# Final context chunk of the projections: extra PSUM banks for the last key and value products, and the last key residual moved to VectorE

A Trainium2 kernel in raw Bass, reviewed for correctness before it was run.

## The reference

~~~python
import numpy as np
import jax
import jax.numpy as jnp
def _softmax(x, axis=-1):
    return jax.nn.softmax(x, axis=axis)
def _gelu(x):
    return jax.nn.gelu(x, approximate=True)
def _silu(x):
    return jax.nn.silu(x)
def _sigmoid(x):
    return jax.nn.sigmoid(x)
def _layernorm(x, axis=-1, eps=1e-05):
    m = jnp.mean(x, axis=axis, keepdims=True)
    v = jnp.var(x, axis=axis, keepdims=True)
    return (x - m) / jnp.sqrt(v + eps)
def _scatter_add(tgt, idx, src, axis=0):
    return tgt.at[idx].add(src)
def _segment_sum(src, seg, n):
    return jax.ops.segment_sum(src, seg, n)
kernel_name = 'mk_flamingo_gated_d1_seqx_r2_e78606'
def setup_inputs(seed: int=0):
    np.random.seed(seed)
    _w = jnp.asarray
    def _rec_inputs():
        import jax
        import jax.numpy as jnp
        _rk = jax.random.key(seed)
        x = -0.0005207 + 1.001 * jax.random.normal(jax.random.fold_in(_rk, 1), (2, 1024, 512), jnp.float32)
        _lenS = 1024 - jax.random.randint(jax.random.fold_in(_rk, 7), (2,), 0, max(1, 1024 // 4) + 1, jnp.int32)
        _lenS2 = 2048 - jax.random.randint(jax.random.fold_in(_rk, 8), (2,), 0, max(1, 2048 // 4) + 1, jnp.int32)
        _ctx_1024P = jax.random.normal(jax.random.fold_in(_rk, 11), (2, 16, 512), jnp.float32)
        _ctx_1024c = jax.random.dirichlet(jax.random.fold_in(_rk, 511), 0.3 * jnp.ones((16,), jnp.float32), (2, 2048))
        _ctx_1024t = jnp.einsum('bsk,bkd->bsd', _ctx_1024c, _ctx_1024P)
        _ctx_1024t = _ctx_1024t * jax.lax.rsqrt(jnp.mean(jnp.square(_ctx_1024t)) + 1e-12) * 0.953939
        ctx_1024 = -1.52775e-05 + 0.999936 * (_ctx_1024t + 0.3 * jax.random.normal(jax.random.fold_in(_rk, 611), (2, 2048, 512), jnp.float32))
        _g = jax.random.normal(jax.random.fold_in(_rk, 9001), (2, 1), jnp.float32)
        _g = jnp.sign(_g) * jnp.maximum(jnp.abs(_g), 1.0) + (_g == 0) * 1.0
        g_xattn = _g[0]
        g_ffn = _g[1]
        return (x, ctx_1024, g_xattn, g_ffn)
    x, ctx_1024, g_xattn, g_ffn = _rec_inputs()
    def _L0_xattn_setup():
        import jax, jax.numpy as jnp
        import numpy as np
        DIM = 512
        HEADS = 16
        DHEAD = 64
        INNER = HEADS * DHEAD
        EPS = 1e-05
        def layer_norm(x, g, b):
            mu = jnp.mean(x, axis=-1, keepdims=True)
            var = jnp.mean(jnp.square(x - mu), axis=-1, keepdims=True)
            return (x - mu) * jax.lax.rsqrt(var + EPS) * g + b
        def apply_rope(x, cos, sin):
            d2 = x.shape[-1] // 2
            x1, x2 = (x[..., :d2], x[..., d2:])
            return jnp.concatenate([x1 * cos - x2 * sin, x2 * cos + x1 * sin], axis=-1)
        key = jax.random.key(seed)
        ks = jax.random.split(key, 10)
        B, N, S = (8, 128, 2048)
        latents = jax.random.normal(ks[0], (B, N, DIM), dtype=jnp.float32)
        context = jax.random.normal(ks[1], (B, S, DIM), dtype=jnp.float32)
        cos = jax.random.uniform(ks[2], (S, DHEAD // 2), dtype=jnp.float32)
        sin = jax.random.uniform(ks[3], (S, DHEAD // 2), dtype=jnp.float32)
        init = lambda k, shp, fan_in: jax.random.normal(k, shp, dtype=jnp.float32) / np.sqrt(fan_in)
        return {'latents': latents, 'context': context, 'cos': cos, 'sin': sin, 'ln_lat_g': jnp.ones((DIM,), jnp.float32), 'ln_lat_b': jnp.zeros((DIM,), jnp.float32), 'ln_ctx_g': jnp.ones((DIM,), jnp.float32), 'ln_ctx_b': jnp.zeros((DIM,), jnp.float32), 'Wq': init(ks[4], (DIM, INNER), DIM), 'Wkv': init(ks[5], (DIM, 2 * INNER), DIM), 'Wo': init(ks[6], (INNER, DIM), INNER), 'bo': jnp.zeros((DIM,), jnp.float32)}
    _L0_xattn_all = _L0_xattn_setup()
    _L0_xattn_in = {k: v for k, v in _L0_xattn_all.items() if k in ('cos', 'sin', 'ln_lat_g', 'ln_lat_b', 'ln_ctx_g', 'ln_ctx_b', 'Wq', 'Wkv', 'Wo', 'bo')}
    del _L0_xattn_all
    def _L0_ffn_setup():
        import jax, jax.numpy as jnp
        import numpy as np
        INT8_MAX = 127.0
        def _absmax_scale(x, axes):
            amax = jnp.max(jnp.abs(x), axis=axes, keepdims=True)
            return jnp.maximum(amax, 1e-12) / INT8_MAX
        key = jax.random.key(seed)
        k1, k2 = jax.random.split(key)
        lhs = jax.random.normal(k1, (4, 4096, 512), dtype=jnp.float32)
        rhs = jax.random.normal(k2, (512, 512), dtype=jnp.float32)
        return {'lhs': lhs, 'rhs': rhs}
    _L0_ffn_all = _L0_ffn_setup()
    _L0_ffn_in = {k: v for k, v in _L0_ffn_all.items() if k in ('rhs',)}
    del _L0_ffn_all
    return {'x': x, 'ctx_1024': ctx_1024, 'g_xattn': g_xattn, 'g_ffn': g_ffn, 'L0_xattn_cos': _L0_xattn_in['cos'], 'L0_xattn_sin': _L0_xattn_in['sin'], 'L0_xattn_ln_lat_g': _L0_xattn_in['ln_lat_g'], 'L0_xattn_ln_lat_b': _L0_xattn_in['ln_lat_b'], 'L0_xattn_ln_ctx_g': _L0_xattn_in['ln_ctx_g'], 'L0_xattn_ln_ctx_b': _L0_xattn_in['ln_ctx_b'], 'L0_xattn_Wq': _L0_xattn_in['Wq'], 'L0_xattn_Wkv': _L0_xattn_in['Wkv'], 'L0_xattn_Wo': _L0_xattn_in['Wo'], 'L0_xattn_bo': _L0_xattn_in['bo'], 'L0_ffn_rhs': _L0_ffn_in['rhs']}
def reference(x, ctx_1024, g_xattn, g_ffn, L0_xattn_cos, L0_xattn_sin, L0_xattn_ln_lat_g, L0_xattn_ln_lat_b, L0_xattn_ln_ctx_g, L0_xattn_ln_ctx_b, L0_xattn_Wq, L0_xattn_Wkv, L0_xattn_Wo, L0_xattn_bo, L0_ffn_rhs):
    import jax
    import jax.numpy as jnp
    def _L0_xattn_ref(latents, context, cos, sin, ln_lat_g, ln_lat_b, ln_ctx_g, ln_ctx_b, Wq, Wkv, Wo, bo):
        import jax, jax.numpy as jnp
        import numpy as np
        DIM = 512
        HEADS = 16
        DHEAD = 64
        INNER = HEADS * DHEAD
        EPS = 1e-05
        def layer_norm(x, g, b):
            mu = jnp.mean(x, axis=-1, keepdims=True)
            var = jnp.mean(jnp.square(x - mu), axis=-1, keepdims=True)
            return (x - mu) * jax.lax.rsqrt(var + EPS) * g + b
        def apply_rope(x, cos, sin):
            d2 = x.shape[-1] // 2
            x1, x2 = (x[..., :d2], x[..., d2:])
            return jnp.concatenate([x1 * cos - x2 * sin, x2 * cos + x1 * sin], axis=-1)
        b, n, _ = latents.shape
        s = context.shape[1]
        lat = layer_norm(latents, ln_lat_g, ln_lat_b)
        ctx = layer_norm(context, ln_ctx_g, ln_ctx_b)
        q = (lat @ Wq).reshape(b, n, HEADS, DHEAD).transpose(0, 2, 1, 3)
        kv = ctx @ Wkv
        k, v = jnp.split(kv, 2, axis=-1)
        k = k.reshape(b, s, HEADS, DHEAD).transpose(0, 2, 1, 3)
        v = v.reshape(b, s, HEADS, DHEAD).transpose(0, 2, 1, 3)
        k = apply_rope(k, cos[None, None], sin[None, None])
        scale = DHEAD ** (-0.5)
        attn = jnp.einsum('bhnd,bhsd->bhns', q, k) * scale
        attn = jnp.clip(attn, -11.0, 11.0)
        attn = jax.nn.softmax(attn, axis=-1)
        out = jnp.einsum('bhns,bhsd->bhnd', attn, v)
        out = out.transpose(0, 2, 1, 3).reshape(b, n, INNER)
        return out @ Wo + bo
    def _L0_ffn_ref(lhs, rhs):
        import jax, jax.numpy as jnp
        import numpy as np
        INT8_MAX = 127.0
        def _absmax_scale(x, axes):
            amax = jnp.max(jnp.abs(x), axis=axes, keepdims=True)
            return jnp.maximum(amax, 1e-12) / INT8_MAX
        lhs_scale = _absmax_scale(lhs, (2,))
        rhs_scale = _absmax_scale(rhs, (0,))
        q_lhs = jnp.clip(jnp.round(lhs / lhs_scale), -INT8_MAX, INT8_MAX).astype(jnp.int8)
        q_rhs = jnp.clip(jnp.round(rhs / rhs_scale), -INT8_MAX, INT8_MAX).astype(jnp.int8)
        acc = jax.lax.dot_general(q_lhs, q_rhs, (((2,), (0,)), ((), ())), preferred_element_type=jnp.int32)
        return acc.astype(jnp.float32) * lhs_scale * rhs_scale
    x = x + jnp.tanh(g_xattn[0]) * _L0_xattn_ref(_layernorm(x, axis=-1), ctx_1024, L0_xattn_cos, L0_xattn_sin, L0_xattn_ln_lat_g, L0_xattn_ln_lat_b, L0_xattn_ln_ctx_g, L0_xattn_ln_ctx_b, L0_xattn_Wq, L0_xattn_Wkv, L0_xattn_Wo, L0_xattn_bo)
    x = x + jnp.tanh(g_ffn[0]) * _L0_ffn_ref(_layernorm(x, axis=-1), L0_ffn_rhs)
    return x
_drawn_inputs = setup_inputs
def setup_inputs(seed=0):
    import zlib
    import numpy as np
    out = dict(_drawn_inputs(seed))
    spreads = {'L0_xattn_ln_lat_g': (1.0, 0.6),
     'L0_xattn_ln_lat_b': (0.0, 0.544),
     'L0_xattn_ln_ctx_g': (1.0, 0.2),
     'L0_xattn_ln_ctx_b': (0.0, 0.1),
     'L0_xattn_bo': (0.0, 0.1)}
    factors = {'L0_xattn_cos': 6.205, 'L0_xattn_sin': 6.148}
    for name, (base, spread) in spreads.items():
        noise = np.random.default_rng([zlib.crc32(name.encode()), seed]).standard_normal(out[name].shape)
        drawn = base * np.exp(spread * noise) if base else spread * noise
        out[name] = jnp.asarray(drawn.astype(out[name].dtype))
    for name, factor in factors.items():
        out[name] = (out[name] * factor).astype(out[name].dtype)
    return out
~~~

## The kernel before

This version passed the check below.

Parts that the change does not touch are left out, as marked.

~~~python
from contextlib import ExitStack
import concourse.bass as bass
from concourse import mybir
F32 = mybir.dt.float32
F32R = mybir.dt.float32r
BF16 = mybir.dt.bfloat16
ALU = mybir.AluOpType
ACT = mybir.ActivationFunctionType
AX = mybir.AxisListType
P = 128
BATCH = 2
NQ = 1024
NS = 2048
DIM = 512
HEADS = 16
DHEAD = 64
HALF = DHEAD // 2
INNER = HEADS * DHEAD
KT = DIM // P
CH = 512
CT = CH // P
QCH = BATCH * NQ // CH
CCH = BATCH * NS // CH
QUADS = HEADS // 4
PAIRS = HEADS // 2
ALLPAIRS = BATCH * PAIRS
STEPS = NS // P
OT = INNER // P
EPS = 1e-5
SCALE = DHEAD**-0.5
CLIP_LOW = 1.670170079024566e-05
CLIP_HIGH = 59874.14171519782
INT8_MAX = 127.0
ROUND = 12582912.0
# ... lines 35 to 49 left out
):
    q_scr = nc.dram_tensor("q_scr", (BATCH, INNER, 2, NQ), F32, kind="Internal").ap()
    k_scr = nc.dram_tensor("k_scr", (BATCH, QUADS, 4, 4, HALF, NS), F32, kind="Internal").ap()
    v_scr = nc.dram_tensor("v_scr", (BATCH * NS, INNER), F32, kind="Internal").ap()
    sum_scr = nc.dram_tensor("sum_scr", (ALLPAIRS, 2, NQ), F32, kind="Internal").ap()
    rec_scr = nc.dram_tensor("rec_scr", (ALLPAIRS, 2, NQ), F32, kind="Internal").ap()
    o_scr = nc.dram_tensor("o_scr", (BATCH, INNER, NQ), F32, kind="Internal").ap()
# ... lines 57 to 154 left out
def tools(nc, ctx):
    def sb(name, shape, dt=F32):
        return ctx.enter_context(nc.sbuf_tensor(name, shape, dt))
    def ps(name, shape, dt=F32):
        return ctx.enter_context(nc.psum_tensor(name, shape, dt))
    def sem(name):
        return ctx.enter_context(nc.semaphore(name))
    return sb, ps, sem
def split_product(pe, acc, stationary, moving, waits=((), (), ())):
    terms = [(s, m) for a, b in ((0, 0), (1, 0), (0, 1))
             for s, m in zip(stationary[a], moving[b], strict=True)]
    for n, (s, m) in enumerate(terms):
        if n % KT == 0:
            for sem, value in waits[n // KT]:
                pe.wait_ge(sem, value)
        last = pe.matmul(acc, s, m, start=(n == 0), stop=(n == len(terms) - 1))
    return last
def projections(nc, ctx, x, context, cos_t, sin_t, affines, wq, wkv, q_scr, k_scr, v_scr,
                ident, ident_bf, ones, eps_col, g_xattn, g_ffn, gates, gate_tanh, w_stage, raw, tok, load_pair):
    sb, ps, sem = tools(nc, ctx)
    WST = 2
# ... lines 176 to 187 left out
    QSLOT = 4
    with ExitStack() as latents_only:
# ... lines 190 to 193 left out
        q_lo = lsb("q_lo", [P, QSLOT, CH], F32R)
    v_out = sb("v_out", [P, CT, INNER])
    k_raw = sb("k_raw", [P, 2, 2, CH])
    k_cos = sb("k_cos", [P, 2, CH])
    k_sin = sb("k_sin", [P, 2, CH])
    k_rot = sb("k_rot", [P, 2, 2, CH])
    k_hi = sb("k_hi", [P, 2, 2, CH], F32R)
    k_lo = sb("k_lo", [P, 2, 2, CH], F32R)
    proj_ps = ps("proj_ps", [P, 4, CH])
    turn_ps = ps("turn_ps", [P, KT, CH])
    consts_set = sem("consts_set")
    ident_set = sem("ident_set")
# ... lines 206 to 221 left out
    front_std_made = sem("front_std_made")
    front_rstd_made = sem("front_rstd_made")
    front_normed = sem("front_normed")
    CHUNK = (slice(0, CT), moments_made, meanvar_made, std_made, rstd_made, normed)
    FRONT = (slice(0, CT // 2), front_moments_made, front_meanvar_made, front_std_made, front_rstd_made, front_normed)
    BACK = (slice(CT // 2, CT),) + CHUNK[1:]
    turned = sem("turned")
    affine_made = sem("affine_made")
    tok_hi_made = sem("tok_hi_made")
    tok_lo_made = sem("tok_lo_made")
    q_summed = sem("q_summed")
    q_hi_made = sem("q_hi_made")
    q_lo_made = sem("q_lo_made")
    q_stored = [sem(f"q_stored{i}") for i in range(QSLOT)]
    v_summed = sem("v_summed")
    v_copied = sem("v_copied")
    v_stored = [sem(f"v_stored{i}") for i in range(CT)]
    k_summed = sem("k_summed")
    k_copied = sem("k_copied")
    k_turning = sem("k_turning")
    k_rotated = sem("k_rotated")
    k_hi_made = sem("k_hi_made")
    k_lo_made = sem("k_lo_made")
    k_stored = [sem(f"k_stored{i}") for i in range(2)]
    MT = INNER // P
    IN_TURN = [(what, j) for j in range(QUADS) for what in "kv"]
    K_AHEAD = IN_TURN[:5] + [("k", 3), ("v", 2), ("v", 3)]
    def last_pass(n):
        return 2 * n + 1 if isinstance(n, int) and n < QCH else n + QCH
    def passes(n):
        return (2 * n, 2 * n + 1) if n < QCH else (n + QCH,)
    def slot_read(eng, n):
        if isinstance(n, int) and n < 2:
            return
        if isinstance(n, int) and n < QCH + 2:
            eng.wait_ge(q_summed, MT * (n - 1))
        else:
            eng.wait_ge(k_summed, QUADS * (n - QCH - 1))
    block = ctx.enter_context(nc.Block())
    @block.sync
    def _(sp):
        def load_chunk(n, slot, src):
            if not isinstance(n, int) or n >= 2:
                sp.wait_ge(turned, KT * (n - 1))
            sp.dma_start(raw[:, slot, :, :], src.rearrange("(t p) d -> p t d", p=P)).then_inc(raw_in[slot], 16)
        def load_rope(c, slot, s0):
            if not isinstance(c, int) or c >= 2:
                sp.wait_ge(k_rotated, 2 * QUADS * (c - 1))
            for f, table in enumerate((cos_t, sin_t)):
                for j in range(4):
                    sp.dma_start(rope[j * HALF:(j + 1) * HALF, slot, f, :],
                                 table[:, bass.ds(s0, CH)]).then_inc(rope_in[slot], 16)
        def load_stage(w):
            s = w % WST
            if w >= WST:
                sp.wait_ge(w_hi_made, w - WST + 1)
                if w - WST < 2:
                    sp.wait_ge(w_lo_made, w - WST + 1)
                else:
                    sp.wait_ge(wkv_lo_made, w - WST - 1)
            if w < 2:
                for k in range(2):
                    row = (2 * w + k) * P
                    sp.dma_start(w_stage[:, s, k * INNER:(k + 1) * INNER], wq[row:row + P, :]).then_inc(stage_in[s], 16)
            else:
                row = (w - 2) * P
                for k in range(2):
# ... lines 289 to 298 left out
        def chunk_rows(n):
            return x[n * CH:(n + 1) * CH, :] if n < QCH else context[(n - QCH) * CH:(n - QCH + 1) * CH, :]
        sp.dma_start(gates[:, 0:1], g_xattn.broadcast_to((P, 1))).then_inc(gates_in, 16)
        sp.dma_start(gates[:, 1:2], g_ffn.broadcast_to((P, 1))).then_inc(gates_in, 16)
# ... lines 303 to 321 left out
        def store_v(c, t, tok0):
            sp.wait_ge(v_copied, CT * c + t + 1)
            sp.dma_start(v_scr[bass.ds(tok0 + t * P, P), :], v_out[:, t, :]).then_inc(v_stored[t], 16)
        def store_k(c, quad, b, s0, part):
            s = quad % 2
            made, t = ((k_hi_made, k_hi), (k_lo_made, k_lo))[part]
            sp.wait_ge(made, QUADS * c + quad + 1)
            for half in range(2):
                sp.dma_start(k_scr[b, quad, :, 2 * part + half, :, bass.ds(s0, CH)],
                             t[:, s, half, :].bitcast(F32)).then_inc(k_stored[s], 16)
        def context_chunk(c, slot, ahead, order=IN_TURN):
            b, s0, tok0 = sp.snap(c // 4), sp.snap((c % 4) * CH), sp.snap(c * CH)
            for what, j in order:
                if what == "k":
                    store_k(c, j, b, s0, 0)
                    if order[order.index(("k", j)) + 1][0] == "k":
                        store_k(c, j, b, s0, 1)
                    continue
                store_v(c, j, tok0)
                before = order[order.index(("v", j)) - 1]
                if before[0] == "k":
                    store_k(c, before[1], b, s0, 1)
                if j == 2 and ahead:
                    load_chunk(c + QCH + 2, slot, context[bass.ds(tok0 + 2 * CH, CH), :])
            if ahead:
                load_rope(c + 2, slot, sp.snap(((c + 2) % 4) * CH))
        with sp.Fori(0, CCH // 2 - 1) as i:
            for slot in range(2):
                context_chunk(2 * i + slot, slot, True)
        context_chunk(CCH - 2, 0, False)
        for s in range(QSLOT):
            sp.wait_ge(q_stored[s], 32 * QCH * MT // QSLOT)
        for s in range(CT):
            sp.wait_ge(v_stored[s], 16 * (CCH - 2))
        for s in range(2):
            sp.wait_ge(k_stored[s], 64 * (CCH - 2) * QUADS // 2)
        sp.wait_ge(turned, KT * (QCH + CCH))
        sp.wait_ge(tok_lo_made, QCH + CCH)
        load_pair(sp, 0, 0, 0, 0, 0)
        context_chunk(CCH - 1, 1, False, K_AHEAD)
        for s in range(QSLOT):
            sp.wait_ge(q_stored[s], 32 * QCH * MT // QSLOT)
        for s in range(CT):
            sp.wait_ge(v_stored[s], 16 * CCH)
        for s in range(2):
            sp.wait_ge(k_stored[s], 64 * CCH * QUADS // 2)
    @block.gpsimd
    def _(pool):
        pool.memset(ident[:, :], 0.0).then_inc(consts_set, 1)
        pool.memset(ident_bf[:, :], 0.0).then_inc(consts_set, 1)
        pool.memset(ones[:, :], 1.0).then_inc(consts_set, 1)
        pool.memset(eps_col[:, :], EPS).then_inc(consts_set, 1)
        pool.wait_ge(consts_set, 4)
        for m in (ident, ident_bf):
            pool.affine_select(out=m[:, :], in_=m[:, :], compare_op=ALU.not_equal, fill=1.0, base=0,
                               pattern=[[-1, P]], channel_multiplier=1).then_inc(ident_set, 1)
        def split_tok(n, slot):
            slot_read(pool, n)
            pool.wait_ge(tok_hi_made, n + 1)
            pool.tensor_tensor(tok_lo[:, slot, :, :], tok[:, :, :], tok_hi[:, slot, :, :].bitcast(F32),
                               ALU.subtract).then_inc(tok_lo_made, 1)
        def split_wkv(w):
            pool.wait_ge(w_hi_made, w + 1)
            k = w - 2
            pool.tensor_tensor(wkv_lo[:, k, :], w_stage[:, w % WST, :], wkv_hi[:, k, :].bitcast(F32),
                               ALU.subtract).then_inc(wkv_lo_made, 1)
        for w in range(2):
            pool.wait_ge(w_hi_made, w + 1)
            pool.tensor_tensor(wq_lo[:, 2 * w:2 * w + 2, :], w_stage[:, w, :],
                               wq_hi[:, 2 * w:2 * w + 2, :].bitcast(F32), ALU.subtract).then_inc(w_lo_made, 1)
        for w in range(2, 6):
            split_wkv(w)
        def context_chunk(c, slot, ahead):
            for j in range(QUADS):
                if not (isinstance(c, int) and c == 0 and j < 2):
                    pool.wait_ge(k_stored[j % 2], 32 * (QUADS * c + j - j % 2))
                pool.wait_ge(k_hi_made, QUADS * c + j + 1)
                pool.tensor_tensor(k_lo[:, j % 2, :, :], k_rot[:, j % 2, :, :],
                                   k_hi[:, j % 2, :, :].bitcast(F32), ALU.subtract).then_inc(k_lo_made, 1)
                if j == 1 and ahead:
                    split_tok(c + QCH + 1, 1 - slot)
        context_chunk(0, 0, True)
        with pool.Fori(0, CCH // 2 - 1) as i:
            for slot in (1, 0):
                context_chunk(2 * i + 2 - slot, slot, True)
        context_chunk(CCH - 1, 1, False)
    @block.scalar
    def _(act):
        def split_weight(w):
            s = w % WST
            act.wait_ge(stage_in[s], 32 * (w // WST + 1))
            dst = wq_hi[:, 2 * w:2 * w + 2, :] if w < 2 else wkv_hi[:, w - 2, :]
            act.activation(dst, w_stage[:, s, :], ACT.Copy).then_inc(w_hi_made, 1)
        def sqrt(p, part=CHUNK):
            tiles, _, meanvar_made, std_made, _, _ = part
            act.wait_ge(meanvar_made, p + 1)
            act.activation(std[:, tiles], meanvar[:, tiles, 1], ACT.Sqrt, bias=eps_col[:, 0:1]).then_inc(std_made, 1)
        def affine(n):
            which = 0 if isinstance(n, int) and n < QCH else 2
            if not isinstance(n, int) or n >= 1:
                act.wait_ge(tok_lo_made, n)
            for k in range(KT):
                act.wait_ge(turned, KT * n + k + 1)
                act.activation(tok[:, k, :], turn_ps[:, k, :], ACT.Identity, bias=gains[:, which + 1, k:k + 1],
                               scale=gains[:, which, k:k + 1]).then_inc(affine_made, 1)
        act.wait_ge(gates_in, 32)
        act.activation(gate_tanh[:, :], gates[:, :], ACT.Tanh)
# ... lines 429 to 438 left out
        for n in range(QCH):
            for m in range(MT):
                g = MT * n + m
                act.wait_ge(q_summed, g + 1)
                if g >= QSLOT:
                    act.wait_ge(q_stored[g % QSLOT], 32 * (g // QSLOT))
                act.activation(q_hi[:, g % QSLOT, :], proj_ps[:, g % 4, :], ACT.Copy).then_inc(q_hi_made, 1)
                if (n, m) == (0, 0):
                    sqrt(2)
                if m == 1 and n + 1 < QCH:
                    sqrt(passes(n + 1)[1])
                if m == 6 and n + 2 <= QCH:
                    sqrt(passes(n + 2)[0])
                if n < 2 and m in (4, 6):
                    split_weight(2 + 2 * n + (m == 6))
                if m == 3:
                    affine(n + 1)
        def context_chunk(c, slot, ahead, order=IN_TURN):
            if ahead:
                sqrt(last_pass(c + QCH + 1))
            for what, j in order:
                if what == "k":
                    if isinstance(c, int) and c == 0 and j == 0:
                        act.wait_ge(q_summed, QCH * MT)
                        for s in range(QSLOT):
                            act.wait_ge(q_stored[s], 32 * QCH * MT // QSLOT)
                    act.wait_ge(k_summed, QUADS * c + j + 1)
                    if not (isinstance(c, int) and c == 0 and j < 2):
                        act.wait_ge(k_turning, QUADS * c + j - 1)
                    act.activation(k_raw[:, j % 2, :, :], proj_ps[:, 2:4, :], ACT.Copy).then_inc(k_copied, 1)
                    continue
                act.wait_ge(v_summed, CT * c + j + 1)
                if not (isinstance(c, int) and c == 0):
                    act.wait_ge(v_stored[j], 16 * c)
                act.activation(v_out[:, j, :], proj_ps[:, 0:2, :], ACT.Copy).then_inc(v_copied, 1)
                if j == 1 and ahead:
                    affine(c + QCH + 1)
        context_chunk(0, 0, True)
        with act.Fori(0, CCH // 2 - 1) as i:
            for slot in (1, 0):
                context_chunk(2 * i + 2 - slot, slot, True)
        act.activation(warm[:, 1:2], eps_col[:, :], ACT.Exp)
        context_chunk(CCH - 1, 1, False, K_AHEAD)
    @block.vector
    def _(dve):
        def measure(n, slot, p, again, part=CHUNK):
            tiles, moments_made, meanvar_made, _, _, normed = part
            if again:
                dve.wait_ge(normed, p)
            elif part is FRONT:
                dve.wait_ge(front_in, 16)
            else:
                dve.wait_ge(raw_in[slot], 16 * chunk_turn(n))
            for t in range(CT)[tiles]:
                last = dve.bn_stats(moments[:, t, :], raw[:, slot, t, :])
            last.then_inc(moments_made, 1)
            dve.wait_ge(moments_made, p + 1)
            dve.memset(spacer[:, :], 0.0)
            for t in range(CT)[tiles]:
                last = dve.bn_aggr(meanvar[:, t, :], moments[:, t, :])
            last.then_inc(meanvar_made, 1)
        def chunk_turn(n):
            return n // 2 + 1
        def normalise(slot, p, part=CHUNK):
            tiles, _, _, std_made, rstd_made, normed = part
# ... lines 504 to 506 left out
            for t in range(CT)[tiles]:
                last = dve.tensor_scalar(raw[:, slot, t, :], raw[:, slot, t, :], meanvar[:, t, 0:1],
                                         rstd[:, t:t + 1], ALU.subtract, ALU.mult)
            last.then_inc(normed, 1)
        def tok_split(n, slot):
            slot_read(dve, n)
            for half in range(2):
                rows = slice(half * KT // 2, (half + 1) * KT // 2)
                dve.wait_ge(affine_made, KT * n + rows.stop)
                last = dve.tensor_copy(tok_hi[:, slot, rows, :], tok[:, rows, :])
            last.then_inc(tok_hi_made, 1)
            if isinstance(n, int) and n <= QCH:
                dve.wait_ge(tok_hi_made, n + 1)
                dve.tensor_tensor(tok_lo[:, slot, :, :], tok[:, :, :], tok_hi[:, slot, :, :].bitcast(F32),
                                  ALU.subtract).then_inc(tok_lo_made, 1)
        for p in range(2):
            measure(0, 0, p, p == 1, FRONT)
# ... lines 524 to 528 left out
        for n in range(QCH):
            slot = (n + 1) % 2
            for m in range(MT):
                g = MT * n + m
                dve.wait_ge(q_hi_made, g + 1)
                dve.tensor_tensor(q_lo[:, g % QSLOT, :], proj_ps[:, g % 4, :],
                                  q_hi[:, g % QSLOT, :].bitcast(F32), ALU.subtract).then_inc(q_lo_made, 1)
                if (n, m) == (0, 0):
                    normalise(1, 2)
# ... lines 538 to 542 left out
                    measure(n + 2, n % 2, passes(n + 2)[0], False)
                if m == 6 and n + 2 <= QCH:
                    normalise(n % 2, passes(n + 2)[0])
                if m == 3:
                    tok_split(n + 1, slot)
        def context_chunk(c, slot, ahead):
            p = last_pass(c + QCH + 1)
            if ahead:
                measure(c + QCH + 1, 1 - slot, p, False)
            dve.wait_ge(rope_in[slot], 128 * (c // 2 + 1))
            for j in range(QUADS):
                g = QUADS * c + j
                s = j % 2
                dve.wait_ge(k_copied, g + 1)
                for f, made in ((0, k_cos), (1, k_sin)):
                    last = dve.tensor_tensor(made[:, :, :], k_raw[:, s, :, :],
                                             rope[:, slot, f:f + 1, :].broadcast_to((P, 2, CH)), ALU.mult)
                last.then_inc(k_turning, 1)
                dve.wait_ge(k_turning, g + 1)
                if not (isinstance(c, int) and c == 0 and j < 2):
                    dve.wait_ge(k_lo_made, g - 1)
                dve.tensor_tensor(k_rot[:, s, 0, :], k_cos[:, 0, :], k_sin[:, 1, :], ALU.subtract).then_inc(k_rotated, 1)
                dve.tensor_tensor(k_rot[:, s, 1, :], k_cos[:, 1, :], k_sin[:, 0, :], ALU.add).then_inc(k_rotated, 1)
                dve.wait_ge(k_rotated, 2 * g + 2)
                if not (isinstance(c, int) and c == 0 and j < 2):
                    dve.wait_ge(k_stored[s], 32 * (g - s))
                dve.tensor_copy(k_hi[:, s, :, :], k_rot[:, s, :, :]).then_inc(k_hi_made, 1)
                if j == 0 and ahead:
                    normalise(1 - slot, p)
                if j == 1 and ahead:
                    tok_split(c + QCH + 1, 1 - slot)
        context_chunk(0, 0, True)
        with dve.Fori(0, CCH // 2 - 1) as i:
            for slot in (1, 0):
                context_chunk(2 * i + 2 - slot, slot, True)
        context_chunk(CCH - 1, 1, False)
    @block.tensor
    def _(pe):
        def turn(n, slot):
            halved = isinstance(n, int) and n == 0
            if halved:
                pe.wait_ge(front_normed, 2)
                for k in range(KT):
                    for t in range(CT // 2):
                        pe.transpose(turn_ps[:, k, t * P:(t + 1) * P], raw[:, slot, t, k * P:(k + 1) * P], ident[:, :])
            pe.wait_ge(normed, last_pass(n) + 1)
            for k in range(KT):
                if not isinstance(n, int) or n >= 1:
                    pe.wait_ge(affine_made, KT * (n - 1) + k + 1)
                for t in range(CT // 2 if halved else 0, CT):
                    last = pe.transpose(turn_ps[:, k, t * P:(t + 1) * P], raw[:, slot, t, k * P:(k + 1) * P],
                                        ident[:, :])
                last.then_inc(turned, 1)
        pe.wait_ge(ident_set, 2)
        turn(0, 0)
        pe.wait_ge(w_hi_made, 2)
        for n in range(QCH):
            slot = n % 2
            for m in range(MT):
                g = MT * n + m
                if g >= 4:
                    pe.wait_ge(q_lo_made, g - 3)
                last = split_product(
                    pe, proj_ps[:, g % 4, :],
                    [[w[:, k, m * P:(m + 1) * P] for k in range(KT)] for w in (wq_hi, wq_lo)],
                    [[t[:, slot, k, :] for k in range(KT)] for t in (tok_hi, tok_lo)],
                    [[(tok_hi_made, n + 1)], [(w_lo_made, 2)], [(tok_lo_made, n + 1)]])
                last.then_inc(q_summed, 1)
                if m == 3:
                    turn(n + 1, 1 - slot)
        pe.wait_ge(w_hi_made, 6)
        pe.wait_ge(wkv_lo_made, 4)
        def context_chunk(c, slot, ahead, order=IN_TURN):
            for what, j in order:
                if what == "k":
                    if not (isinstance(c, int) and c == 0 and j == 0):
                        pe.wait_ge(k_copied, QUADS * c + j)
                    for half in range(2):
                        if isinstance(c, int) and c == 0 and j == 0:
                            pe.wait_ge(q_lo_made, QCH * MT - 1 + half)
                        cols = (2 * j + half) * P
                        last = split_product(
                            pe, proj_ps[:, 2 + half, :],
                            [[w[:, k, cols:cols + P] for k in range(KT)] for w in (wkv_hi, wkv_lo)],
                            [[t[:, slot, k, :] for k in range(KT)] for t in (tok_hi, tok_lo)],
                            [[(tok_hi_made, c + QCH + 1)], [], [(tok_lo_made, c + QCH + 1)]])
                    last.then_inc(k_summed, 1)
                    continue
                if not (isinstance(c, int) and c == 0 and j == 0):
                    pe.wait_ge(v_copied, CT * c + j)
                for half in range(2):
                    cols = INNER + half * CH
                    last = split_product(
                        pe, proj_ps[:, half, :],
                        [[t[:, slot, k, j * P:(j + 1) * P] for k in range(KT)] for t in (tok_hi, tok_lo)],
                        [[w[:, k, cols:cols + CH] for k in range(KT)] for w in (wkv_hi, wkv_lo)])
                last.then_inc(v_summed, 1)
                if j == 1 and ahead:
                    turn(c + QCH + 1, 1 - slot)
        context_chunk(0, 0, True)
        with pe.Fori(0, CCH // 2 - 1) as i:
            for slot in (1, 0):
                context_chunk(2 * i + 2 - slot, slot, True)
        context_chunk(CCH - 1, 1, False, K_AHEAD)
def attention(nc, ctx, load_pair, k_st, q_st, v_st, kqv_in, late, ends, gate_tanh, wo, bo, rhs_t,
              rhs_raw, o_scr, ident, ident_bf, ones):
    sb, ps, sem = tools(nc, ctx)
    PSLOT = 4
    k_st.append(sb("k_st1", [P, 2, NS], F32R))
    q_st.append(sb("q_st1", [P, 2, 2, NQ], F32R))
    v_st.append(sb("v_st1", [P, STEPS, P]))
    prob = sb("prob", [P, 2, PSLOT, NQ])
    prob_sum = sb("prob_sum", [P, 2, 2, NQ])
    wo_raw = sb("wo_raw", [P, 2, DIM])
    rhs_int = sb("rhs_int", [P, KT, DIM], BF16)
    rhs_amax = sb("rhs_amax", [P, KT])
    rhs_scale = sb("rhs_scale", [P, KT])
    rhs_inv = sb("rhs_inv", [P, KT])
    diag = sb("diag", [P, KT, P])
    bo_row = sb("bo_row", [P, DIM])
    score_ps = ps("score_ps", [P, 2, NQ])
# ... lines 664 to 683 left out
    KQV = 16 * 7
    WO_PIECES = OT // 2
    def first(n, k=1):
        return isinstance(n, int) and n < k
    def all_pairs(eng, body):
        body(0, 0)
# ... lines 690 to 727 left out
    def _(pe):
        def scores(n, slot, s):
            if s == 0:
                pe.wait_ge(kqv_in[slot], KQV * (n // 2 + 1))
            for a in range(2):
                g = 2 * (STEPS * n + s) + a
                if not (first(n) and s == 0):
                    pe.wait_ge(exped, g - 1)
                for half in range(2):
                    cols = slice(half * 512, (half + 1) * 512)
                    for part in range(2):
                        last = pe.matmul(score_ps[:, a, cols], k_st[slot][:, a, s * P:(s + 1) * P],
                                         q_st[slot][:, a, part, cols], start=(part == 0), stop=(part == 1))
                last.then_inc(scored, 1)
        def values(n, slot, s):
            g = STEPS * n + s
            pe.wait_ge(clipped, 2 * g + 2)
            if s == 0 and not first(n):
                pe.wait_ge(late.o_copied, n)
            for half in range(2):
                cols = slice(half * 512, (half + 1) * 512)
                for a in range(2):
                    rows = slice(a * DHEAD, (a + 1) * DHEAD)
# ... lines 751 to 753 left out
        def sums(n, slot):
# ... lines 755 to 758 left out
            if not first(n):
                pe.wait_ge(late.sum_copied, n)
            for half in range(2):
                cols = slice(half * 512, (half + 1) * 512)
                for a in range(2):
                    last = pe.matmul(sum_ps[a * DHEAD:(a + 1) * DHEAD, cols], ones[:, 0:DHEAD],
# ... lines 765 to 792 left out
    def _(act):
        def exps(n, s):
            for a in range(2):
                g = STEPS * n + s
                act.wait_ge(scored, 2 * g + a + 1)
                if not (first(n) and s < PSLOT):
                    act.wait_ge(valued, g - PSLOT + 1)
                    behind = max(s - PSLOT, 1) if s >= PSLOT else s - PSLOT + 1
                    act.wait_ge(added[a], (STEPS - 1) * n + behind)
                act.activation(prob[:, a, s % PSLOT, :], score_ps[:, a, :], ACT.Exp, scale=SCALE).then_inc(exped, 1)
        def copy_values(n):
            act.wait_ge(valued, STEPS * (n + 1))
            if not first(n):
                act.wait_ge(late.o_made, n)
            act.activation(late.o_raw[:, :], value_ps[:, :], ACT.Copy).then_inc(late.o_copied, 1)
        def copy_sums(n):
            act.wait_ge(summed, n + 1)
            if not first(n):
                act.wait_ge(late.sum_stored, 16 * n)
            act.activation(late.sum_row[:, :], sum_ps[:, :], ACT.Copy).then_inc(late.sum_copied, 1)
        def pair(n, slot):
            exps(n, 0)
            if not first(n):
                copy_values(n - 1)
            for s in range(1, STEPS):
# ... lines 818 to 820 left out
                if isinstance(n, int) and n == 0 and s in range(3, 3 + 2 * WO_PIECES, 2):
                    w = (s - 3) // 2
                    act.wait_ge(wo_in, 16 * (w + 1))
                    act.activation(late.wo_hi[:, 2 * w:2 * w + 2, :], wo_raw[:, :, :], ACT.Copy).then_inc(wo_hi_made, 1)
                if isinstance(n, int) and n == 1 and s == 8:
                    act.wait_ge(rhs_turned, 1)
                    act.activation(late.rhs_qt[:, :, :], rhs_ps, ACT.Copy).then_inc(rhs_copied, 1)
                if isinstance(n, int) and n == 1 and s == 11:
                    act.wait_ge(row_made, 1)
                    act.activation(late.scale_row[:, :], row_ps, ACT.Copy).then_inc(row_copied, 1)
        all_pairs(act, pair)
        copy_values(ALLPAIRS - 1)
        copy_sums(ALLPAIRS - 1)
    def add_probs(eng, a, n, slot, s):
        eng.wait_ge(clipped, 2 * (STEPS * n + s) + a + 1)
        total = prob_sum[:, slot, a, :]
        if s == 1:
            if not first(n, 2):
                eng.wait_ge(summed, n - 1)
            eng.tensor_tensor(total, prob[:, a, 0, :], prob[:, a, 1, :], ALU.add).then_inc(added[a], 1)
        else:
            eng.wait_ge(added[a], (STEPS - 1) * n + s - 1)
            eng.tensor_tensor(total, total, prob[:, a, s % PSLOT, :], ALU.add).then_inc(added[a], 1)
    @block.vector
    def _(dve):
        def quantise_rhs(k):
# ... lines 847 to 865 left out
            if k == 3:
                dve.wait_ge(rhs_step, 5)
                dve.tensor_scalar(rhs_int[:, :, :], rhs_raw[:, :, :], ROUND, None, ALU.subtract).then_inc(rhs_step, 1)
                for t in range(KT):
                    dve.tensor_scalar(diag[:, t, :], ident[:, :], rhs_scale[:, t:t + 1], None,
# ... lines 871 to 885 left out
    def _(pool):
        def pair(n, slot):
            for s in range(1, STEPS):
# ... lines 889 to 891 left out
                if isinstance(n, int) and n == 0 and s in range(3, 3 + 2 * WO_PIECES, 2):
# ... lines 893 to 895 left out
                    pool.tensor_tensor(late.wo_lo[:, rows, :], wo_raw[:, :, :], late.wo_hi[:, rows, :].bitcast(F32),
                                       ALU.subtract).then_inc(wo_lo_made, 1)
        pool.wait_ge(bo_in, 16)
        pool.tensor_scalar(late.bo_gated[:, :], bo_row[:, :], gate_tanh[:, 0:1], None, ALU.mult)
        all_pairs(pool, pair)
def output(nc, ctx, x, o_scr, out, late, ends, gate_tanh, ident_bf, eps_col):
    sb, ps, sem = tools(nc, ctx)
    TILES = BATCH * NQ // P
    TPB = NQ // P
    DEPTH = 5
    PEELED = 6
    LAST = ALLPAIRS - 1
# ... lines 908 to 928 left out
    wo_ps = ps("wo_ps", [P, 2, DIM])
    turn_ps = ps("turn3_ps", [P, 2, 2 * KT, P], BF16)
    ffn_ps = ps("ffn_ps", [P, 2, DIM])
    x_loaded = [sem(f"x_loaded{i}") for i in range(2)]
# ... lines 933 to 938 left out
    CHAIN = 8
# ... lines 940 to 948 left out
    def first(t, k=1):
        return isinstance(t, int) and t < k
    def there(t):
        return not isinstance(t, int) or 0 <= t < TILES
    def all_turns(eng, turn):
        for t in range(PEELED):
# ... lines 955 to 960 left out
    def mid_slot(eng, t):
        return t % 4 if isinstance(t, int) else eng.snap(t % 4)
    block = ctx.enter_context(nc.Block())
    @block.sync
# ... lines 965 to 988 left out
    def _(pe):
        def turn(t, slots):
# ... lines 991 to 998 left out
            def attend(part):
                for n in part:
                    last = pe.matmul(wo_ps[:, slots[1], :], *terms[n], start=(n == 0), stop=(n == 3 * OT - 1))
                return last
            if terms:
                attend(range(0, 2 * OT))
            if there(t - 3):
# ... lines 1006 to 1009 left out
                for k in range(KT):
                    last = pe.transpose(turn_ps[:, s, k, :], y_int[:, s, k * P:(k + 1) * P], ident_bf[:, :])
                last.then_inc(int_turned, 1)
            if terms:
# ... lines 1014 to 1025 left out
    def _(act):
        def turn(t, slots):
            if there(t):
                s = slots[0]
                act.wait_ge(late.o_loaded[s], 16 * (t // 2 + 1))
                if not first(t, 2):
                    act.wait_ge(attended, t - 1)
                act.activation(o_hi[:, s, :, :], late.o_in[:, s, :, :], ACT.Copy).then_inc(o_hi_made, 1)
            if there(t - 2):
                s = slots[2]
                act.wait_ge(meanvar_made, t - 1)
                act.activation(std[:, s, :], meanvar[:, s, 1:2], ACT.Sqrt, bias=eps_col[:, 0:1]).then_inc(std_made, 1)
            if there(t - 3):
                s = slots[3]
                act.wait_ge(int_turned, t - 2)
                if not first(t - 3, 2):
                    act.wait_ge(multiplied, t - 4)
                act.activation(y_qt[:, s, :, :], turn_ps[:, s, 0:KT, :], ACT.Copy).then_inc(qt_copied, 1)
            if there(t - 5):
                s = slots[5]
# ... lines 1046 to 1050 left out
    def _(dve):
# ... lines 1052 to 1072 left out
        def quantise(t, slots):
# ... lines 1074 to 1078 left out
            dve.tensor_scalar(y[:, :], x_mid[:, s4, :], meanvar[:, s, 0:1], rstd[:, 0:1],
                              ALU.subtract, ALU.mult).then_inc(chain, 1)
            dve.wait_ge(chain, base + 3)
            dve.tensor_reduce(amax[:, :], y[:, :], AX.X, ALU.max, apply_absolute_value=True).then_inc(chain, 1)
# ... lines 1083 to 1093 left out
            if not first(t - 2, 2):
                dve.wait_ge(int_turned, t - 3)
            dve.tensor_scalar(y_int[:, s, :], y_clip[:, :], ROUND, None, ALU.subtract).then_inc(int_made, 1)
        def turn(t, slots):
            if there(t - 2):
# ... lines 1099 to 1106 left out
    def _(pool):
        def turn(t, slots):
            if there(t):
                s = slots[0]
                pool.wait_ge(o_hi_made, t + 1)
                pool.tensor_tensor(o_lo[:, s, :, :], late.o_in[:, s, :, :], o_hi[:, s, :, :].bitcast(F32),
                                   ALU.subtract).then_inc(o_lo_made, 1)
            if there(t - 1):
                s = slots[1]
# ... lines 1116 to 1128 left out
def kernel(x, ctx_1024, g_xattn, g_ffn, L0_xattn_cos, L0_xattn_sin, L0_xattn_ln_lat_g, L0_xattn_ln_lat_b,
# ... lines 1130 to 1134 left out
    wkv = np.asarray(L0_xattn_Wkv)
    wk = wkv[:, :INNER].reshape(DIM, QUADS, 4, 2, HALF).transpose(0, 1, 3, 2, 4).reshape(DIM, INNER)
    affines = np.stack([np.asarray(v).reshape(KT, P) for v in (
        L0_xattn_ln_lat_g, L0_xattn_ln_lat_b, L0_xattn_ln_ctx_g, L0_xattn_ln_ctx_b)]).transpose(2, 0, 1)
# ... lines 1139 to 1154 left out
    args = [nc.dram_tensor(name, a.shape, mybir.dt.from_np(a.dtype), kind="ExternalInput").ap()
            for name, a in arrays.items()]
    result = nc.dram_tensor("out_dram", (BATCH * NQ, DIM), F32, kind="ExternalOutput").ap()
# ... lines 1158 to 1161 left out
~~~

## The change

The tail of the projection phase is shortened. In the last context chunk the transposes are finished, so the quad-3 key product and the last value product accumulate in the four idle banks of `turn_ps`. TensorE then no longer waits for ScalarE to empty `proj_ps`. The low part of the last key quad is computed by VectorE straight after its high part, instead of by the slower GpSimd, so that the final stores can start sooner.

~~~diff
--- before.py
+++ after.py
@@ -245,8 +245,12 @@
     k_stored = [sem(f"k_stored{i}") for i in range(2)]
     MT = INNER // P
     IN_TURN = [(what, j) for j in range(QUADS) for what in "kv"]
     K_AHEAD = IN_TURN[:5] + [("k", 3), ("v", 2), ("v", 3)]
+    def banks(what, j, order):
+        first_bank = 2 if what == "k" else 0
+        acc = turn_ps if order is K_AHEAD and j == 3 else proj_ps
+        return acc[:, first_bank:first_bank + 2, :]
     def last_pass(n):
         return 2 * n + 1 if isinstance(n, int) and n < QCH else n + QCH
     def passes(n):
         return (2 * n, 2 * n + 1) if n < QCH else (n + QCH,)
@@ -392,8 +396,10 @@
         for w in range(2, 6):
             split_wkv(w)
         def context_chunk(c, slot, ahead):
             for j in range(QUADS):
+                if isinstance(c, int) and c == CCH - 1 and j == QUADS - 1:
+                    continue
                 if not (isinstance(c, int) and c == 0 and j < 2):
                     pool.wait_ge(k_stored[j % 2], 32 * (QUADS * c + j - j % 2))
                 pool.wait_ge(k_hi_made, QUADS * c + j + 1)
                 pool.tensor_tensor(k_lo[:, j % 2, :, :], k_rot[:, j % 2, :, :],
@@ -464,14 +470,14 @@
                             act.wait_ge(q_stored[s], 32 * QCH * MT // QSLOT)
                     act.wait_ge(k_summed, QUADS * c + j + 1)
                     if not (isinstance(c, int) and c == 0 and j < 2):
                         act.wait_ge(k_turning, QUADS * c + j - 1)
-                    act.activation(k_raw[:, j % 2, :, :], proj_ps[:, 2:4, :], ACT.Copy).then_inc(k_copied, 1)
+                    act.activation(k_raw[:, j % 2, :, :], banks(what, j, order), ACT.Copy).then_inc(k_copied, 1)
                     continue
                 act.wait_ge(v_summed, CT * c + j + 1)
                 if not (isinstance(c, int) and c == 0):
                     act.wait_ge(v_stored[j], 16 * c)
-                act.activation(v_out[:, j, :], proj_ps[:, 0:2, :], ACT.Copy).then_inc(v_copied, 1)
+                act.activation(v_out[:, j, :], banks(what, j, order), ACT.Copy).then_inc(v_copied, 1)
                 if j == 1 and ahead:
                     affine(c + QCH + 1)
         context_chunk(0, 0, True)
         with act.Fori(0, CCH // 2 - 1) as i:
@@ -566,8 +572,12 @@
                 dve.wait_ge(k_rotated, 2 * g + 2)
                 if not (isinstance(c, int) and c == 0 and j < 2):
                     dve.wait_ge(k_stored[s], 32 * (g - s))
                 dve.tensor_copy(k_hi[:, s, :, :], k_rot[:, s, :, :]).then_inc(k_hi_made, 1)
+                if isinstance(c, int) and c == CCH - 1 and j == QUADS - 1:
+                    dve.wait_ge(k_hi_made, g + 1)
+                    dve.tensor_tensor(k_lo[:, s, :, :], k_rot[:, s, :, :], k_hi[:, s, :, :].bitcast(F32),
+                                      ALU.subtract).then_inc(k_lo_made, 1)
                 if j == 0 and ahead:
                     normalise(1 - slot, p)
                 if j == 1 and ahead:
                     tok_split(c + QCH + 1, 1 - slot)
@@ -614,27 +624,29 @@
         pe.wait_ge(wkv_lo_made, 4)
         def context_chunk(c, slot, ahead, order=IN_TURN):
             for what, j in order:
                 if what == "k":
-                    if not (isinstance(c, int) and c == 0 and j == 0):
+                    if order is K_AHEAD and j == 3:
+                        pe.wait_ge(affine_made, KT * (QCH + CCH))
+                    elif not (isinstance(c, int) and c == 0 and j == 0):
                         pe.wait_ge(k_copied, QUADS * c + j)
                     for half in range(2):
                         if isinstance(c, int) and c == 0 and j == 0:
                             pe.wait_ge(q_lo_made, QCH * MT - 1 + half)
                         cols = (2 * j + half) * P
                         last = split_product(
-                            pe, proj_ps[:, 2 + half, :],
+                            pe, banks(what, j, order)[:, half, :],
                             [[w[:, k, cols:cols + P] for k in range(KT)] for w in (wkv_hi, wkv_lo)],
                             [[t[:, slot, k, :] for k in range(KT)] for t in (tok_hi, tok_lo)],
                             [[(tok_hi_made, c + QCH + 1)], [], [(tok_lo_made, c + QCH + 1)]])
                     last.then_inc(k_summed, 1)
                     continue
-                if not (isinstance(c, int) and c == 0 and j == 0):
+                if not (isinstance(c, int) and c == 0 and j == 0) and not (order is K_AHEAD and j == 3):
                     pe.wait_ge(v_copied, CT * c + j)
                 for half in range(2):
                     cols = INNER + half * CH
                     last = split_product(
-                        pe, proj_ps[:, half, :],
+                        pe, banks(what, j, order)[:, half, :],
                         [[t[:, slot, k, j * P:(j + 1) * P] for k in range(KT)] for t in (tok_hi, tok_lo)],
                         [[w[:, k, cols:cols + CH] for k in range(KT)] for w in (wkv_hi, wkv_lo)])
                 last.then_inc(v_summed, 1)
                 if j == 1 and ahead:
~~~

## The check

The check is the build for the chip, then a run in the instruction-level simulator with its race detector on. The run must end, and the outputs must be finite and agree with the reference within bounds. The ways it can end:

A. it passes
B. a data race: two accesses to the same memory (SBUF, PSUM or DRAM) that nothing orders, a PSUM bank conflict among them
C. a semaphore race: a wait that different increments can meet, or an increment or clear that is not ordered with a wait and can change what the wait sees
D. deadlock or hang: instructions wait on each other for ever, whether the build finds the cycle, the simulator stops, or the run times out
E. NaN or inf turns up in an output or on the way
F. wrong values: finite, but they differ from the reference by more than the check allows
G. a read of memory that was never written or still holds another tile's data, or an access out of bounds
H. the build refuses the kernel: no space, an operand or instruction that the hardware rules do not allow, or a check of the builder such as low-precision accumulation
I. the chip stops the program with an error

## The review, before the run

The constants are `QCH` = 4, `CCH` = 8, `QUADS` = `CT` = `KT` = 4. The last chunk is c = 7, with order k0 v0 k1 v1 k2 k3 v2 v3. Its key quads are g = 28 to 31.

**PSUM reuse.** `banks` sends k3 to `turn_ps[:, 2:4]` and v3 to `turn_ps[:, 0:2]`. The last readers of `turn_ps` are the `affine` calls for n = 0 to 11. They give 12 × 4 = 48 increments, and `pe.wait_ge(affine_made, KT * (QCH + CCH))` waits for 48. The last `turn` is n = 11, issued in chunk 6, earlier on the same engine. v3 follows k3 on TensorE, so it inherits that wait. Safe.

**Dropped waits.** k3 no longer needs k2's copy, because the banks differ. v2 still waits `v_copied` ≥ 30 before it overwrites `proj_ps[:, 0:2]`. v3 goes to other banks. While ScalarE reads `proj_ps` 2:4 for k2, TensorE writes `turn_ps` 2:4, so no bank is shared. Each product starts with `start=(n == 0)`. Safe.

**ScalarE side.** It uses the same `banks` and the same `order` object, so `order is K_AHEAD` agrees on both engines. `k_summed` and `v_summed` come only from TensorE, in order. `k_raw` slot 1 is still guarded by `k_turning` ≥ 30. Safe.

**`k_lo` slot 1.** VectorE overwrites g = 29's residual. Before the high copy it waits `k_stored[1]` ≥ 32 × 30 = 960. Fifteen earlier odd quads at 64 each make 960, so both parts of g = 29 have been stored. `dve.wait_ge(k_hi_made, g + 1)` orders its own high copy before the subtraction. Safe.

**`k_lo_made`.** This semaphore now has two producers in the last chunk. GpSimd gives increments for g = 0 to 30, which is 31. VectorE gives one for g = 31. SP reads intermediate values: `sp.wait_ge(made, QUADS * c + quad + 1)` is 31 for k2's low part and 32 for k3's.

The value 31 is meant to say that GpSimd finished g = 30 in `k_lo[:, 0]`. What must VectorE have seen before its own increment?
- `dve.wait_ge(k_lo_made, g - 1)` with g = 31 is 30, so it covers only g = 29.
- `k_stored[1]` ≥ 960 covers g = 29's stores, which SP issues before k2's.
- `k_copied` ≥ 32 comes from ScalarE's k3 copy, which waits on `k_summed` and `k_turning` ≥ 30, not on GpSimd.
- `k_hi_made` ≥ 32 is VectorE's own count.

None of these waits for GpSimd's g = 30. With the count at 30, VectorE's g = 31 increment can raise it to 31 while GpSimd is still writing `k_lo[:, 0]`. SP's wait for 31 is then met by the wrong increment, and the DMA may store a stale or half-written residual for quad 2. Waiting for 31 on VectorE before its subtraction would close this.

In simulated time GpSimd probably wins. It starts once g = 30's high copy is done, while VectorE still has two full multiplies, two half-size combinations, a copy and the subtraction. Values would then be right, but no wait enforces that order, and a race detector examines the order.

`tok_lo_made` also has two producers, but they are chained. GpSimd's first increment, for n = 5, waits on `tok_hi_made` ≥ 6. VectorE reaches that value only after its own n = 4 low split. The new pair has no such link.

**Deadlock.** GpSimd skips its j = 3 and VectorE supplies the 32nd increment, so SP's final wait of 32 is met. No cycle found.

**Shapes and numerics.** Slicing a two-bank view and then indexing `half` gives the same `[P, 512]` output. The subtraction is the same fp32 operation. Both SBUF inputs start at partition 0.

Least trusted: the last `k_lo_made` increment on VectorE against SP's wait for 31.

A 12%, B 8%, C 75%, D 1%, E 0.5%, F 1%, G 1%, H 1%, I 0.5%.

Forecast: C.

## The result

The version failed with a semaphore race.

~~~text
SemaphoreRace: DVE (I-1793) increments semaphore 148:k_lo_made from 31 to 32 and is not ordered after SP (I-650)'s wait for it >= 31, which can be met by Pool (I-793) (incremented it to 31) and also by this update: on hardware the wait may pass after either.
~~~

## The repair

A later version passed the same check. Against the failing version:

~~~diff
--- before.py
+++ after.py
@@ -236,18 +236,19 @@
     v_summed = sem("v_summed")
     v_copied = sem("v_copied")
     v_stored = [sem(f"v_stored{i}") for i in range(CT)]
     k_summed = sem("k_summed")
     k_copied = sem("k_copied")
     k_turning = sem("k_turning")
     k_rotated = sem("k_rotated")
     k_hi_made = sem("k_hi_made")
     k_lo_made = sem("k_lo_made")
+    last_k_lo_made = sem("last_k_lo_made")
     k_stored = [sem(f"k_stored{i}") for i in range(2)]
     MT = INNER // P
     IN_TURN = [(what, j) for j in range(QUADS) for what in "kv"]
     K_AHEAD = IN_TURN[:5] + [("k", 3), ("v", 2), ("v", 3)]
     def banks(what, j, order):
         first_bank = 2 if what == "k" else 0
         acc = turn_ps if order is K_AHEAD and j == 3 else proj_ps
         return acc[:, first_bank:first_bank + 2, :]
     def last_pass(n):
@@ -323,19 +324,22 @@
                     load_stage(4 + m // 2)
                 if n == 3 and m in (2, 4):
                     load_rope(m // 2 - 1, m // 2 - 1, (m // 2 - 1) * CH)
         def store_v(c, t, tok0):
             sp.wait_ge(v_copied, CT * c + t + 1)
             sp.dma_start(v_scr[bass.ds(tok0 + t * P, P), :], v_out[:, t, :]).then_inc(v_stored[t], 16)
         def store_k(c, quad, b, s0, part):
             s = quad % 2
             made, t = ((k_hi_made, k_hi), (k_lo_made, k_lo))[part]
-            sp.wait_ge(made, QUADS * c + quad + 1)
+            if part == 1 and isinstance(c, int) and c == CCH - 1 and quad == QUADS - 1:
+                sp.wait_ge(last_k_lo_made, 1)
+            else:
+                sp.wait_ge(made, QUADS * c + quad + 1)
             for half in range(2):
                 sp.dma_start(k_scr[b, quad, :, 2 * part + half, :, bass.ds(s0, CH)],
                              t[:, s, half, :].bitcast(F32)).then_inc(k_stored[s], 16)
         def context_chunk(c, slot, ahead, order=IN_TURN):
             b, s0, tok0 = sp.snap(c // 4), sp.snap((c % 4) * CH), sp.snap(c * CH)
             for what, j in order:
                 if what == "k":
                     store_k(c, j, b, s0, 0)
                     if order[order.index(("k", j)) + 1][0] == "k":
@@ -570,19 +574,19 @@
                 dve.tensor_tensor(k_rot[:, s, 0, :], k_cos[:, 0, :], k_sin[:, 1, :], ALU.subtract).then_inc(k_rotated, 1)
                 dve.tensor_tensor(k_rot[:, s, 1, :], k_cos[:, 1, :], k_sin[:, 0, :], ALU.add).then_inc(k_rotated, 1)
                 dve.wait_ge(k_rotated, 2 * g + 2)
                 if not (isinstance(c, int) and c == 0 and j < 2):
                     dve.wait_ge(k_stored[s], 32 * (g - s))
                 dve.tensor_copy(k_hi[:, s, :, :], k_rot[:, s, :, :]).then_inc(k_hi_made, 1)
                 if isinstance(c, int) and c == CCH - 1 and j == QUADS - 1:
                     dve.wait_ge(k_hi_made, g + 1)
                     dve.tensor_tensor(k_lo[:, s, :, :], k_rot[:, s, :, :], k_hi[:, s, :, :].bitcast(F32),
-                                      ALU.subtract).then_inc(k_lo_made, 1)
+                                      ALU.subtract).then_inc(last_k_lo_made, 1)
                 if j == 0 and ahead:
                     normalise(1 - slot, p)
                 if j == 1 and ahead:
                     tok_split(c + QCH + 1, 1 - slot)
         context_chunk(0, 0, True)
         with dve.Fori(0, CCH // 2 - 1) as i:
             for slot in (1, 0):
                 context_chunk(2 * i + 2 - slot, slot, True)
         context_chunk(CCH - 1, 1, False)
~~~

## Which parts matter

Each of these was run through the same check:

- only the part of the repair at lines 245 to 245 (from `k_stored = [sem(f"k_stored{i}") for i in range(2)]`) of the failing version: failed with a semaphore race, as before
- the repair without its part at lines 332 to 332 (from `sp.wait_ge(made, QUADS * c + quad + 1)`) of the failing version: deadlocked ("DeadlockException: Deadlock detected! / simulate(): machine quiescent with 5 timeline(s) still parked — deadlock: /   core 0 I-3401: parked on SemWait { wait: SyncWait { sync_type: semaphore, id: 97, ant_name: Some("barrier_Pool_Activation_PE_DVE_SP_release"), wait_mode: sem_ge_imm, wait_value: Some(1), wait_reg: None }, receive_overhead_ns: 4 }")
- the repair without its part at lines 579 to 579 (from `ALU.subtract).then_inc(k_lo_made, 1)`) of the failing version: failed with a semaphore race, as before

## Why

The change gave the semaphore `k_lo_made` a second producer. GpSimd skips its last key quad with `if isinstance(c, int) and c == CCH - 1 and j == QUADS - 1:` and `continue`. VectorE computes that quad's low part instead and ends with `ALU.subtract).then_inc(k_lo_made, 1)`.

With `QUADS` = 4 and `CCH` = 8, the last chunk is c = 7 and its key quads are g = 28 to 31. GpSimd increments for g = 0 to 30, which is 31 times. VectorE increments once, for g = 31.

SP reads this count as a sequence number: `sp.wait_ge(made, QUADS * c + quad + 1)`. For the low part of quad 2 the wait is for 31, and it should mean that GpSimd has finished `k_lo[:, 0, :, :]` for g = 30. A count does not say who incremented it.

VectorE's order towards g = 30 on GpSimd has to come from its waits for g = 31:
- `dve.wait_ge(k_lo_made, g - 1)` is a wait for 30, which covers g = 29 only.
- `dve.wait_ge(k_stored[s], 32 * (g - s))` is 32 × 30 = 960. Fifteen odd quads at 64 each give 960, so it covers the stores of g = 29. In K_AHEAD order SP issues those before it waits for 31.
- The `k_copied` wait leads to ScalarE and TensorE, and the `k_turning`, `k_rotated` and `k_hi_made` waits to VectorE itself.

So VectorE's increment is ordered neither after GpSimd's increment for g = 30 nor after SP's wait. From 30, either engine can produce 31. In the simulated run GpSimd came first and VectorE moved the count "from 31 to 32". The detector still reports it, because the wait can be met by either update.

The repair gives VectorE's increment its own semaphore. There are three parts, and each was tested:
- The declaration `last_k_lo_made = sem("last_k_lo_made")` alone changes nothing; the same race is reported.
- Without the VectorE line that increments `last_k_lo_made`, VectorE still raises `k_lo_made`, and the race is reported again.
- Without the change in `store_k`, SP waits for 32 on `k_lo_made`, which now gets only 31 increments. The run deadlocks. The message prints one of five parked timelines, at a barrier release. That SP is the one stuck at 32 follows from the count.

The new VectorE increment therefore removes the race, and the SP branch lets the run end. This is a cure and not a silencing: 31 on `k_lo_made` can now come only from GpSimd's g = 30, and `last_k_lo_made` only from VectorE's subtraction. The data that each DMA reads is tied to its own producer.

The PSUM part of the change, `banks` and `pe.wait_ge(affine_made, KT * (QCH + CCH))`, is unchanged in the later version that passed. So are GpSimd's skip and VectorE's subtraction itself. As far as the check shows, only the choice of semaphore was wrong.

The evidence does not settle whether a wait for 31 on VectorE before its subtraction would also pass (not run). It would order VectorE after GpSimd's increment. The message, however, complains that VectorE's update is not ordered after SP's wait.

## On a chip

It could do harm: if VectorE's increment lands before GpSimd finishes g = 30, SP's wait for 31 passes and its DMA stores the stale or half-written low part of quad 2 to `k_scr`. The code leaves that order open, and the Trainium skill's architecture overview says that engines run in parallel and synchronise only through semaphores. How often it would happen is not shown, and in the simulated run GpSimd came first.

## The review in hindsight

The review forecast C and named the exact pair: VectorE's last `k_lo_made` increment against SP's wait for 31. The deciding step was to list waits that VectorE passes before its increment and to find that "None of these waits for GpSimd's g = 30." It also separated likely timing from order: "no wait enforces that order, and a race detector examines the order." The tool's "from 31 to 32" agrees with its guess that GpSimd wins in simulated time.

The contrast with `tok_lo_made` holds on the printed code: ScalarE's `act.wait_ge(tok_lo_made, n)` and VectorE's wait on `affine_made` chain the two producers there.

One claim goes further than the evidence. "Waiting for 31 on VectorE before its subtraction would close this" is sound for the data, but it was not run. The message says that VectorE's update is not ordered after SP's wait, and that line alone does not give this order; whether the detector would still object is not shown. The repair that passed used a separate semaphore.

## What to carry to other kernels

When work moves from one engine to another and keeps its old semaphore, list every wait on that semaphore for an intermediate value. For each, ask whether the new producer's increment could supply that value first. A total that still adds up, here 31 + 1 = 32, says nothing about the intermediate waits. A separate semaphore for the moved instruction cured this case, but the waiter must move with it: with only the producer moved, the run deadlocked.
